# Reordering one trip of the scan pipeline: interleaved VectorE chains, the skip product on GpSimd, earlier state update, later dispatch and shared add

A Trainium2 kernel in raw Bass, reviewed for correctness before it was run.

## The reference

~~~python
import numpy as np
import jax
import jax.numpy as jnp
def _softmax(x, axis=-1):
    return jax.nn.softmax(x, axis=axis)
def _gelu(x):
    return jax.nn.gelu(x, approximate=True)
def _silu(x):
    return jax.nn.silu(x)
def _sigmoid(x):
    return jax.nn.sigmoid(x)
def _layernorm(x, axis=-1, eps=1e-05):
    m = jnp.mean(x, axis=axis, keepdims=True)
    v = jnp.var(x, axis=axis, keepdims=True)
    return (x - m) / jnp.sqrt(v + eps)
def _scatter_add(tgt, idx, src, axis=0):
    return tgt.at[idx].add(src)
def _segment_sum(src, seg, n):
    return jax.ops.segment_sum(src, seg, n)
kernel_name = 'mk_seq_postln_d1_jaxref_r8_6560d0'
def setup_inputs(seed: int=0):
    np.random.seed(seed)
    _w = jnp.asarray
    def _L0_attn_setup():
        import jax, jax.numpy as jnp
        import numpy as np
        D_MODEL = 128
        D_STATE = 128
        D_CONV = 4
        EXPAND = 2
        HEADDIM = 64
        D_INNER = EXPAND * D_MODEL
        NHEADS = D_INNER // HEADDIM
        CONV_DIM = D_INNER + 2 * D_STATE
        D_IN_PROJ = 2 * D_INNER + 2 * D_STATE + NHEADS
        EPS = 1e-05
        B, L = (2, 512)
        key = jax.random.key(seed)
        ks = jax.random.split(key, 8)
        return {'x': jax.random.normal(ks[0], (B, L, D_MODEL), dtype=jnp.float32), 'in_proj_w': jax.random.normal(ks[1], (D_MODEL, D_IN_PROJ), dtype=jnp.float32) * 0.02, 'conv_w': jax.random.normal(ks[2], (D_CONV, CONV_DIM), dtype=jnp.float32) * 0.2, 'conv_b': jnp.zeros((CONV_DIM,), dtype=jnp.float32), 'norm_w': jnp.ones((D_INNER,), dtype=jnp.float32), 'out_proj_w': jax.random.normal(ks[3], (D_INNER, D_MODEL), dtype=jnp.float32) * 0.02, 'dt_bias': jax.random.normal(ks[4], (NHEADS,), dtype=jnp.float32) * 0.1, 'A_log': jax.random.normal(ks[5], (NHEADS,), dtype=jnp.float32) * 0.1, 'D': jnp.ones((NHEADS,), dtype=jnp.float32)}
    _L0_attn_in = _L0_attn_setup()
    def _L0_ffn_setup():
        import jax, jax.numpy as jnp
        import numpy as np
        D_MODEL = 128
        HIDDEN = 256
        E_ROUTED = 14
        E_SHARED = 2
        TOP_K = 2
        EPS = 1e-09
        RMS_EPS = 1.1920929e-07
        def _ffn(xn, rw, W1, W2):
            ms = jnp.mean(xn * xn, axis=-1, keepdims=True)
            h = xn * jax.lax.rsqrt(ms + RMS_EPS) * rw
            return jax.nn.silu(h @ W1) @ W2
        key = jax.random.key(seed)
        ks = jax.random.split(key, 9)
        B, T = (2, 128)
        x = jax.random.normal(ks[0], (B, T, D_MODEL), dtype=jnp.float32)
        router_w = jax.random.normal(ks[1], (D_MODEL, E_ROUTED), dtype=jnp.float32) * 0.006
        rms_w = jnp.ones((E_ROUTED, D_MODEL), dtype=jnp.float32)
        w1 = jax.random.normal(ks[2], (E_ROUTED, D_MODEL, HIDDEN), dtype=jnp.float32) * 0.02
        w2 = jax.random.normal(ks[3], (E_ROUTED, HIDDEN, D_MODEL), dtype=jnp.float32) * 0.02
        rms_w_s = jnp.ones((E_SHARED, D_MODEL), dtype=jnp.float32)
        w1_s = jax.random.normal(ks[4], (E_SHARED, D_MODEL, HIDDEN), dtype=jnp.float32) * 0.02
        w2_s = jax.random.normal(ks[5], (E_SHARED, HIDDEN, D_MODEL), dtype=jnp.float32) * 0.02
        return {'x': x, 'router_w': router_w, 'rms_w': rms_w, 'w1': w1, 'w2': w2, 'rms_w_s': rms_w_s, 'w1_s': w1_s, 'w2_s': w2_s}
    _L0_ffn_in = _L0_ffn_setup()
    _d = {'L0_attn_x': _L0_attn_in['x'], 'L0_attn_in_proj_w': _L0_attn_in['in_proj_w'], 'L0_attn_conv_w': _L0_attn_in['conv_w'], 'L0_attn_conv_b': _L0_attn_in['conv_b'], 'L0_attn_norm_w': _L0_attn_in['norm_w'], 'L0_attn_out_proj_w': _L0_attn_in['out_proj_w'], 'L0_attn_dt_bias': _L0_attn_in['dt_bias'], 'L0_attn_A_log': _L0_attn_in['A_log'], 'L0_attn_D': _L0_attn_in['D'], 'L0_ffn_router_w': _L0_ffn_in['router_w'], 'L0_ffn_rms_w': _L0_ffn_in['rms_w'], 'L0_ffn_w1': _L0_ffn_in['w1'], 'L0_ffn_w2': _L0_ffn_in['w2'], 'L0_ffn_rms_w_s': _L0_ffn_in['rms_w_s'], 'L0_ffn_w1_s': _L0_ffn_in['w1_s'], 'L0_ffn_w2_s': _L0_ffn_in['w2_s']}
    _x0 = _d['L0_attn_x']
    _d['L0_attn_x'] = jax.random.normal(jax.random.fold_in(jax.random.key(seed), 1), (8, 1024, 128), dtype=_x0.dtype)
    del _x0
    return _d
def reference(L0_attn_x, L0_attn_in_proj_w, L0_attn_conv_w, L0_attn_conv_b, L0_attn_norm_w, L0_attn_out_proj_w, L0_attn_dt_bias, L0_attn_A_log, L0_attn_D, L0_ffn_router_w, L0_ffn_rms_w, L0_ffn_w1, L0_ffn_w2, L0_ffn_rms_w_s, L0_ffn_w1_s, L0_ffn_w2_s):
    def _L0_attn_ref(x, in_proj_w, conv_w, conv_b, norm_w, out_proj_w, dt_bias, A_log, D):
        import jax, jax.numpy as jnp
        import numpy as np
        D_MODEL = 128
        D_STATE = 128
        D_CONV = 4
        EXPAND = 2
        HEADDIM = 64
        D_INNER = EXPAND * D_MODEL
        NHEADS = D_INNER // HEADDIM
        CONV_DIM = D_INNER + 2 * D_STATE
        D_IN_PROJ = 2 * D_INNER + 2 * D_STATE + NHEADS
        EPS = 1e-05
        B, L = (2, 512)
        Bb, Ll, _ = x.shape
        zxbcdt = jnp.einsum('bld,df->blf', x, in_proj_w)
        z, xBC, dt = jnp.split(zxbcdt, [D_INNER, D_INNER + CONV_DIM], axis=-1)
        xp = jnp.pad(xBC, ((0, 0), (D_CONV - 1, 0), (0, 0)))
        y_conv = conv_b
        for k in range(D_CONV):
            y_conv = y_conv + xp[:, k:k + Ll, :] * conv_w[D_CONV - 1 - k]
        xBC = jax.nn.silu(y_conv)
        x_part, B_part, C_part = jnp.split(xBC, [D_INNER, D_INNER + D_STATE], axis=-1)
        x_heads = x_part.reshape(Bb, Ll, NHEADS, HEADDIM)
        dt = jax.nn.softplus(dt + dt_bias)
        A = -jnp.exp(A_log)
        state0 = jnp.zeros((Bb, NHEADS, HEADDIM, D_STATE), dtype=x.dtype)
        def scan_fn(state, inp):
            dt_t, x_t, B_t, C_t = inp
            decay = jnp.exp(A[None, :] * dt_t)
            state = state * decay[:, :, None, None]
            state = state + (x_t * dt_t[:, :, None])[..., None] * B_t[:, None, None, :]
            y_t = jnp.einsum('bhpn,bn->bhp', state, C_t)
            return (state, y_t)
        _, y_acc = jax.lax.scan(scan_fn, state0, (dt.transpose(1, 0, 2), x_heads.transpose(1, 0, 2, 3), B_part.transpose(1, 0, 2), C_part.transpose(1, 0, 2)))
        y = y_acc.transpose(1, 0, 2, 3).reshape(Bb, Ll, D_INNER)
        y = y + x_part * jnp.repeat(D, HEADDIM)[None, None, :]
        g = y * jax.nn.silu(z)
        g = g * jax.lax.rsqrt(jnp.mean(g ** 2, axis=-1, keepdims=True) + EPS) * norm_w
        return jnp.einsum('bld,df->blf', g, out_proj_w)
    def _L0_ffn_ref(x, router_w, rms_w, w1, w2, rms_w_s, w1_s, w2_s):
        import jax, jax.numpy as jnp
        import numpy as np
        D_MODEL = 128
        HIDDEN = 256
        E_ROUTED = 14
        E_SHARED = 2
        TOP_K = 2
        EPS = 1e-09
        RMS_EPS = 1.1920929e-07
        def _ffn(xn, rw, W1, W2):
            ms = jnp.mean(xn * xn, axis=-1, keepdims=True)
            h = xn * jax.lax.rsqrt(ms + RMS_EPS) * rw
            return jax.nn.silu(h @ W1) @ W2
        B, T, D = x.shape
        N = B * T
        xf = x.reshape(N, D)
        gates = jax.nn.softmax(xf @ router_w, axis=-1)
        top_v, top_i = jax.lax.top_k(gates, TOP_K)
        masked = jnp.zeros_like(gates).at[jnp.arange(N)[:, None], top_i].set(top_v)
        masked = masked / (masked.sum(axis=-1, keepdims=True) + EPS)
        routed = jax.vmap(lambda rw_, W1_, W2_: _ffn(xf, rw_, W1_, W2_))(rms_w, w1, w2)
        routed_out = jnp.einsum('end,ne->nd', routed, masked)
        shared = jax.vmap(lambda rw_, W1_, W2_: _ffn(xf, rw_, W1_, W2_))(rms_w_s, w1_s, w2_s).sum(0)
        return (routed_out + shared).reshape(B, T, D)
    x = L0_attn_x
    x = _layernorm(x + _L0_attn_ref(x, L0_attn_in_proj_w, L0_attn_conv_w, L0_attn_conv_b, L0_attn_norm_w, L0_attn_out_proj_w, L0_attn_dt_bias, L0_attn_A_log, L0_attn_D), axis=-1)
    x = _layernorm(x + _L0_ffn_ref(x, L0_ffn_router_w, L0_ffn_rms_w, L0_ffn_w1, L0_ffn_w2, L0_ffn_rms_w_s, L0_ffn_w1_s, L0_ffn_w2_s), axis=-1)
    return x
_drawn_inputs = setup_inputs
def setup_inputs(seed=0):
    import zlib
    import numpy as np
    out = dict(_drawn_inputs(seed))
    spreads = {'L0_attn_conv_b': (0.0, 0.1),
     'L0_attn_norm_w': (1.0, 0.2),
     'L0_attn_D': (1.0, 0.595),
     'L0_ffn_rms_w': (1.0, 0.6),
     'L0_ffn_rms_w_s': (1.0, 0.6)}
    factors = {'L0_attn_dt_bias': 64.0, 'L0_attn_A_log': 200.0}
    for name, (base, spread) in spreads.items():
        noise = np.random.default_rng([zlib.crc32(name.encode()), seed]).standard_normal(out[name].shape)
        drawn = base * np.exp(spread * noise) if base else spread * noise
        out[name] = jnp.asarray(drawn.astype(out[name].dtype))
    for name, factor in factors.items():
        out[name] = (out[name] * factor).astype(out[name].dtype)
    return out
~~~

## The kernel before

This version passed the check below.

Parts that the change does not touch are left out, as marked.

~~~python
from contextlib import ExitStack
import concourse.bass as bass
from concourse import mybir
F32 = mybir.dt.float32
F32R = mybir.dt.float32r
BF16 = mybir.dt.bfloat16
I32 = mybir.dt.int32
U32 = mybir.dt.uint32
ET = mybir.EngineType
ALU = mybir.AluOpType
ACT = mybir.ActivationFunctionType
AX = mybir.AxisListType
P = 128
BANK = 512
TAPS = 4
TOP_K = 2
LN_EPS = 1e-5
RMS_EPS = 1.1920929e-07
GATE_EPS = 1e-9
A_FLOOR = -200.0
LOG1P_TERMS = 8
class Queue:
    def __init__(self, name, counts):
        self.name, self.steps, self.seen, self.counts = name, [], {}, counts
    def put(self, make, after=(), signal=None, by=1):
        waits = []
        for done in after:
            if done is not None and self.seen.get(done[0], 0) < done[1]:
                self.seen[done[0]] = done[1]
                waits.append(done)
        token = None
        if signal is not None:
            self.counts[signal] = self.counts.get(signal, 0) + by
            token = (signal, self.counts[signal])
        self.steps.append((waits, make, signal, by))
        return token
    def play(self, engine, semaphores):
        for waits, make, signal, by in self.steps:
            for name, value in waits:
                engine.wait_ge(semaphores[name], value)
            made = make(engine)
            if signal is not None:
                made.then_inc(semaphores[signal], by)
class Ring:
    def __init__(self, buffers):
        self.buffers, self.free, self.at = buffers, [()] * len(buffers), -1
    def take(self):
        self.at = (self.at + 1) % len(self.buffers)
        return self.at, self.buffers[self.at], self.free[self.at]
def mamba_moe(nc, xT_d, x_d, w_in_d, conv_w_d, conv_b_d, norm_w_d, w_out_d, dt_bias_d, a_log_d,
              d_skip_d, router_d, rms_w_d, w1_d, w2_d, out_d):
    D = xT_d.shape[0]
    TOK = xT_d.shape[1]
    NB = 8
    NC = TOK // P
    CPB = NC // NB
    NT = NC // 4
    TPB = NT // NB
    NH = dt_bias_d.shape[1]
    DI = norm_w_d.shape[1] * P
    HD = DI // NH
    NBLK = conv_b_d.shape[1]
    NE = w1_d.shape[1] // (2 * P)
    NR = router_d.shape[1]
    HB = 2
    W = 4 * P
    REGION = TOK + P
    SLOT_TILES = -(-(TOP_K * TOK // P + NR - 1) // 8) * 8
    NOWHERE = TOP_K * TOK
    dispatched = nc.dram_tensor("dispatched", [(NR + 1) * REGION, D + 1], F32, kind="Internal").ap()
    returned = nc.dram_tensor("returned", [TOP_K * TOK, D], F32, kind="Internal").ap()
    counts = {}
    pe, act, dve, pool, sp = (Queue(n, counts) for n in ("pe", "act", "dve", "pool", "sp"))
    with ExitStack() as ctx:
        def sb(name, shape, dt=F32):
            return ctx.enter_context(nc.sbuf_tensor(name, shape, dt))
        xT = sb("xT", [P, TOK])
        x = sb("x", [P, NC, D])
        w_in = sb("w_in", [P, w_in_d.shape[1]])
        conv_w = sb("conv_w", [P, NBLK, TAPS])
        conv_b = sb("conv_b", [P, NBLK])
        norm_w = sb("norm_w", [P, DI // P])
        w_out = sb("w_out", [P, DI // P, D])
        dt_bias = sb("dt_bias", [P, NH])
        a_log = sb("a_log", [P, NH])
        d_skip = sb("d_skip", [P, NH])
        router = sb("router", [P, P])
        rms_w = sb("rms_w", [P, NE])
# ... lines 89 to 105 left out
        a_lo = sb("a_lo", [P, NC, NH], F32R)
        into = sb("into", [P, NC, NH])
        outof = sb("outof", [P, NC, NH])
        whole = sb("whole", [P, NC, NH])
# ... lines 110 to 113 left out
        raw = [sb(f"raw{i}", [P, TAPS - 1 + W]) for i in range(3)]
        tail = sb("tail", [P, NBLK, TAPS - 1])
        xbcT_area = sb("xbcT_area", [P, 2, NBLK, W])
        xbcT = [xbcT_area[:, i] for i in range(2)]
        w2_routed = xbcT_area[:].rearrange("p n k i -> p (n k i)")[:, 0:NR * HB * D].rearrange("p (e f) -> p e f", e=NR)
        zs = [sb(f"zs{i}", [P, DI]) for i in range(3)]
        xb = [sb(f"xb{i}", [P, DI + P]) for i in range(4)]
        gram = [sb(f"gram{i}", [P, P]) for i in range(2)]
        mix = [sb(f"mix{i}", [P, NH, P]) for i in range(2)]
        xdt = [sb(f"xdt{i}", [P, DI + HD]) for i in range(2)]
        xend = [sb(f"xend{i}", [P, DI]) for i in range(2)]
        xskip = sb("xskip", [P, DI])
        state = [sb(f"state{i}", [P, DI]) for i in range(2)]
        state_kept = sb("state_kept", [P, DI])
        y_carried = sb("y_carried", [P, DI])
        y_inside = sb("y_inside", [P, DI])
        g = [sb(f"g{i}", [P, DI]) for i in range(2)]
# ... lines 131 to 141 left out
        ROW = D + 1
# ... lines 143 to 161 left out
        banks = [ctx.enter_context(nc.psum_tensor(f"bank{i}", [P, BANK], F32)) for i in range(8)]
        act_banks, dve_banks = Ring(banks[0:3]), Ring(banks[3:6])
        proj_bank, down_bank = banks[6], banks[7]
        bank_free = {"proj": (), "down": ()}
        GROUPS = SLOT_TILES // 4
# ... lines 167 to 187 left out
        xT_in[0] = load(sp, xT[:, 0:span], xT_d[:, 0:span], "xT0_loaded")
        params = [load(act, t if n == "router" else t[:], d, f"{n}_loaded") for n, t, d in (
            ("dt_bias", dt_bias, dt_bias_d), ("a_log", a_log, a_log_d), ("d_skip", d_skip, d_skip_d),
            ("conv_w", conv_w, conv_w_d), ("conv_b", conv_b, conv_b_d), ("norm_w", norm_w, norm_w_d),
            ("w_out", w_out, w_out_d), ("router", router[:, 0:NR], router_d), ("rms_w", rms_w, rms_w_d))]
        (dt_bias_in, a_log_in, d_skip_in, conv_w_in, conv_b_in, norm_w_in, w_out_in, router_in,
         rms_w_in) = params
        for b in range(NB):
# ... lines 196 to 203 left out
        def const(make, after=()):
            return pool.put(make, after=after, signal="consts")
        m1 = const(lambda e: e.memset(ones[:], 1.0))
        const(lambda e: e.memset(neg_half[:], -0.5))
# ... lines 208 to 237 left out
        def steps_of(c0, c1):
# ... lines 239 to 268 left out
            d = dve.put(lambda e: e.tensor_tensor(a_lo[:, cut, :], al, a_hi[:, cut, :].bitcast(F32), ALU.subtract), [d], "dt")
            for lhs, dst in ((upto, into), (beyond, outof), (ones, whole)):
                i, bank, free = act_banks.take()
                s_ps = bank[:, 0:n * NH]
# ... lines 273 to 280 left out
        def arows_of(c, steps):
            for buf, part in zip(arow[c % len(arow)], (a_hi, a_lo)):
                arow_done[c] = pool.put(lambda e, buf=buf, part=part: e.tensor_tensor(buf[:], upto[:].unsqueeze(1).to_broadcast([P, NH, P]),
                                                                                      part[:, c, :].bitcast(F32).unsqueeze(2).to_broadcast([P, NH, P]), ALU.mult),
                                        [steps[0], consts, arow_free[c % len(arow)]], "arow")
# ... lines 286 to 294 left out
            act_banks.free[i] = (a,)
            return a
        raw_free = {}
        tail_done = {}
        xbc_done = {}
        xbc_read = {}
        conv_in, conv_sum = {}, {}
        def conv_project(u):
            t, k = divmod(u, NBLK)
            b, r, o = t // TPB, raw[u % len(raw)], xbcT[t % 2]
            free_r = raw_free.get(u - len(raw), ())
            if t % TPB == 0:
                halo = pool.put(lambda e: e.memset(r[:, 0:TAPS - 1], 0.0), free_r, "halo")
            else:
                halo = pool.put(lambda e: e.tensor_copy(r[:, 0:TAPS - 1], tail[:, k, :]), [*free_r, tail_done[k]], "halo")
            i, bank, free = act_banks.take()
            m = pe.put(lambda e: e.matmul(bank[:], w_in[:, DI + k * P:DI + (k + 1) * P], xT[:, t * W:(t + 1) * W], start=True, stop=True),
                       [xT_in[b], w_in_in, *free], "xbc")
            a = act.put(lambda e: e.activation(r[:, TAPS - 1:], bank[:], ACT.Copy), [m, *free_r], "xbc_raw")
            a2 = act.put(lambda e: e.activation(o[:, k, :], bank[:], ACT.Identity, scale=conv_w[:, k, 0:1], bias=conv_b[:, k:k + 1]),
                         [conv_w_in, conv_b_in, xbc_read.get((t - 2, k))], "xbc_raw")
            act_banks.free[i] = (a2,)
            conv_in[u] = (a, a2, halo)
        def conv_taps(u):
            t, k = divmod(u, NBLK)
            r, o = raw[u % len(raw)], xbcT[t % 2]
            a, d, halo = conv_in[u]
            tail_done[k] = pool.put(lambda e: e.tensor_copy(tail[:, k, :], r[:, W:W + TAPS - 1]), [a, halo], "tail")
            for n in range(TAPS - 1):
                d = dve.put(lambda e, n=n: e.scalar_tensor_tensor(o[:, k, :], r[:, n:n + W], conv_w[:, k, TAPS - 1 - n:TAPS - n], o[:, k, :], ALU.mult, ALU.add),
                            [d, halo], "conv")
            raw_free[u] = (d, tail_done[k])
            conv_sum[u] = d
        def conv_silu(u):
            t, k = divmod(u, NBLK)
            o = xbcT[t % 2]
            xbc_done[t, k] = act.put(lambda e: e.activation(o[:, k, :], o[:, k, :], ACT.Silu), [conv_sum[u]], "xbc_silu")
        zs_free = [None] * len(zs)
        def z_of(c):
            i, bank, free = act_banks.take()
            s = c % len(zs)
            m = pe.put(lambda e: e.matmul(bank[:, 0:DI], xT[:, c * P:(c + 1) * P], w_in[:, 0:DI], start=True, stop=True),
                       [xT_in[c // CPB], w_in_in, *free], "z")
            a = act.put(lambda e: e.activation(zs[s][:], bank[:, 0:DI], ACT.Silu), [m, zs_free[s]], "z_silu")
            act_banks.free[i] = (a,)
            return a
        free_xb, free_gram, free_mix, free_xdt, free_xend, free_xskip, free_y = ([()] * 2 for _ in range(7))
        state_done = {}
        state_read = {}
        g_free = [()] * len(g)
        heads = lambda ap: ap.rearrange("p (h e) -> p h e", h=NH)
        per_head = lambda s: s.unsqueeze(2).to_broadcast([P, NH, HD])
        def sum_squares(dst, src, after):
            i, buf, free = squares.take()
            a = act.put(lambda e: e.activation(buf[:, 0:src.shape[1]], src, ACT.Square, accum_out=dst), [after, *free], "squares")
            squares.free[i] = (a,)
            return a
        chunk = {}
        def turn_xb(c):
            t, at = c // 4, (c % 4) * P
            o, buf = xbcT[t % 2], xb[c % len(xb)]
            i, bank, free = act_banks.take()
            for k in range(3):
                m = pe.put(lambda e, k=k: e.transpose(bank[:, k * P:(k + 1) * P], o[:, k, at:at + P], ident[:]), [xbc_done[t, k], consts, *free], "token_major")
            a = act.put(lambda e: e.activation(buf[:], bank[:, 0:3 * P], ACT.Copy), [m, *chunk.get(c - len(xb), {}).get("xb_free", ())], "xb")
            act_banks.free[i] = (a,)
            if c % 4 == 3:
                for k in range(2):
                    xbc_read[t, k] = m
            chunk[c] = dict(xb=a)
        def gram_and_state_add(c, cs):
            i, bank, free = dve_banks.take()
            if c < NC:
                t, at = c // 4, (c % 4) * P
                o = xbcT[t % 2]
                m = pe.put(lambda e: e.matmul(bank[:, DI:DI + P], o[:, 2, at:at + P], o[:, 3, at:at + P], start=True, stop=True), [xbc_done[t, 2], xbc_done[t, 3], *free], "gram")
                if c % 4 == 3:
                    xbc_read[t, 2] = m
                chunk[c]["gram"] = (bank, m, i)
            if cs >= 0:
                h, buf = cs % 2, xb[cs % len(xb)]
                m = pe.put(lambda e: e.matmul(bank[:, 0:DI], buf[:, DI:DI + P], xend[h][:], start=True, stop=True), [chunk[cs]["xend"], chunk[cs]["xb"], *free], "state_add")
                free_xend[h] = (m,)
                if c < NC:
                    chunk[c]["gram"] = (bank, m, i)
                chunk[cs]["xb_free"] = (*chunk[cs].get("xb_free", ()), m)
                chunk[cs]["add"] = (bank, m, i)
        def outputs(c):
            t, at, h = c // 4, (c % 4) * P, c % 2
            o = xbcT[t % 2]
            i, bank, free = dve_banks.take()
            for k in range(NH):
                m = pe.put(lambda e, k=k: e.matmul(bank[:, k * HD:k * HD + P], mix[h][:, k, :], xdt[h][:, k * HD:k * HD + P], start=True, stop=True),
                           [chunk[c]["mix"], chunk[c]["xdt"], *free], "y_inside")
            free_mix[h] = (m,)
            free_xdt[h] = (m, chunk[c]["xend"])
            if c % CPB:
                m = pe.put(lambda e: e.matmul(bank[:, DI:2 * DI], o[:, 3, at:at + P], state[(c - 1) % 2][:], start=True, stop=True), [state_done[c - 1]], "y_carried")
                state_read[c - 1] = (*state_read.get(c - 1, ()), m)
            if c % 4 == 3:
                xbc_read[t, 3] = m
            chunk[c]["out"] = (bank, m, i)
        def masked_gram(c):
            bank, m, i = chunk[c]["gram"]
            d = dve.put(lambda e: e.tensor_tensor(gram[c % 2][:], bank[:, DI:DI + P], upto[:], ALU.mult), [m, *free_gram[c % 2], consts], "gram_masked")
            chunk[c]["gram_masked"] = d
            dve_banks.free[i] = (d,)
        def next_state(c):
            bank, m, i = chunk[c]["add"]
            before = state_read.get(c - 2, ())
            if c % CPB == 0:
                d = dve.put(lambda e: e.tensor_copy(state[c % 2][:], bank[:, 0:DI]), [m, *before], "state")
            else:
                d = dve.put(lambda e: e.tensor_tensor(state[c % 2][:], bank[:, 0:DI], state_kept[:], ALU.add), [m, kept[c], *before], "state")
            state_done[c] = d
            dve_banks.free[i] = (d,)
        kept = {}
        def keep_state(c):
            if c % CPB:
                kept[c] = pool.put(lambda e: e.tensor_tensor(heads(state_kept[:]), heads(state[(c - 1) % 2][:]), per_head(whole[:, c, :]), ALU.mult), [state_done[c - 1], head[1], rest[1]], "state_kept")
                state_read[c - 1] = (*state_read.get(c - 1, ()), kept[c])
        def scale_x(c):
            h, xv = c % 2, heads(xb[c % len(xb)][:, 0:DI])
            d = dve.put(lambda e: e.tensor_tensor(heads(xdt[h][:, 0:DI]), xv, per_head(dt[:, c, :]), ALU.mult), [chunk[c]["xb"], consts, *free_xdt[h]], "xdt")
            chunk[c]["xdt"] = d
            chunk[c]["xend"] = dve.put(lambda e: e.tensor_tensor(heads(xend[h][:]), heads(xdt[h][:, 0:DI]), per_head(outof[:, c, :]), ALU.mult), [d, head[1], rest[1], *free_xend[h]], "xend")
            chunk[c]["xb_free"] = (d,)
        def mixing(c):
            slot, h = c % len(decay), c % 2
            d = dve.put(lambda e: e.tensor_tensor(mix[h][:], decay[slot], gram[h][:].unsqueeze(1).to_broadcast([P, NH, P]), ALU.mult),
                        [dec[c], chunk[c]["gram_masked"], *free_mix[h]], "mix")
            decay_free[slot] = d
            free_gram[h] = (d,)
            chunk[c]["mix"] = d
        def gate_y(c):
            bank, m, i = chunk[c]["out"]
            px = dve.put(lambda e: e.tensor_tensor(heads(xskip[:]), heads(xb[c % len(xb)][:, 0:DI]), per_head(d_skip[:]), ALU.mult), [d_skip_in, chunk[c]["xb"]], "xskip")
            chunk[c]["xb_free"] = (*chunk[c]["xb_free"], px)
            if c % CPB:
                dve.put(lambda e: e.tensor_tensor(heads(y_carried[:]), heads(bank[:, DI:2 * DI]), per_head(into[:, c, :]), ALU.mult), [m], "y")
            d = dve.put(lambda e: e.tensor_tensor(y_inside[:], bank[:, 0:DI], xskip[:], ALU.add), [m, px], "y")
            dve_banks.free[i] = (d,)
            if c % CPB:
                d = dve.put(lambda e: e.tensor_tensor(y_inside[:], y_carried[:], y_inside[:], ALU.add), [d], "y")
            gi, zi = c % len(g), c % len(zs)
            d = dve.put(lambda e: e.tensor_tensor(g[gi][:], y_inside[:], zs[zi][:], ALU.mult), [d, zt[c], *g_free[gi]], "gated")
            zs_free[zi] = d
            gated[c] = d
        gT_free = [None, None]
        gT_done = {}
        def pow_of(dst, src, mul, add, after, signal, keep=None):
            base = dst if keep is None else keep
            one = pool.put(lambda e: e.tensor_scalar(base, src, mul, add, ALU.mult, ALU.add), after, signal)
            return pool.put(lambda e: e.tensor_tensor(dst, base, neg_half[:, 0:src.shape[1]], ALU.pow), [one], signal)
        def turn_g(c):
            gi = c % len(g)
            chunk[c]["g_ss"] = sum_squares(g_ss[:, c:c + 1], g[gi][:], gated[c])
            i, bank, free = act_banks.take()
            for k in range(DI // P):
                m = pe.put(lambda e, k=k: e.transpose(bank[:, k * P:(k + 1) * P], g[gi][:, k * P:(k + 1) * P], ident[:]), [gated[c], *free], "gT")
            g_free[gi] = (m, chunk[c]["g_ss"])
            a = act.put(lambda e: e.activation(gT[c % 2][:].rearrange("p k i -> p (k i)"), bank[:, 0:DI], ACT.Copy), [m, gT_free[c % 2]], "gT_copied")
            act_banks.free[i] = (a,)
            gT_done[c] = a
        def project(c):
            j = c % 4
            for k in range(DI // P):
                m = pe.put(lambda e, k=k: e.matmul(proj_bank[:, j * D:(j + 1) * D], gT[c % 2][:, k, :], w_out[:, k, :], start=(k == 0), stop=(k == DI // P - 1)),
                           [gT_done[c], w_out_ready, *bank_free["proj"]], "out_proj")
            gT_free[c % 2] = m
            if j == 3:
                projected[c // 4] = m
                g_rs_done[c // 4] = pow_of(g_rs[:, c - 3:c + 1], g_ss[:, c - 3:c + 1], 1.0 / DI, LN_EPS, [chunk[c]["g_ss"]], "g_rs")
        projected, g_rs_done, stats = {}, {}, {}
        def residual(t):
            c0, m, rs = 4 * t, projected[t], g_rs_done[t]
            for n in range(4):
                d = dve.put(lambda e, n=n: e.scalar_tensor_tensor(x[:, c0 + n, :], proj_bank[:, n * D:(n + 1) * D], g_rs[:, c0 + n:c0 + n + 1], x[:, c0 + n, :], ALU.mult, ALU.add), [m, rs, x_in[c0 // CPB]], "residual")
            bank_free["proj"] = (d,)
            stats[t] = ln_stats(t, d)
# ... lines 475 to 502 left out
        def target_rows(t):
            buf = rows[t % 2]
            targets[t] = pool.put(lambda e: e.iota(buf[:, :, :, D:ROW].bitcast(I32).rearrange("p k c o -> p k (c o)"), pattern=[[TOK, TOP_K], [P, 4]], base=4 * t * P, channel_multiplier=1), rows_free[t % 2], "row_targets")
        def feed(t):
            c0, cut, buf, rs = 4 * t, slice(4 * t, 4 * t + 4), rows[t % 2], x_rs_done[t]
            rq_done[t] = dve.put(lambda e: e.tensor_tensor(x_rq[:, cut], x_ms[:, cut], x_rs[:, cut], ALU.mult), [rs], "x_rq")
            for k in range(TOP_K):
                for c in range(c0, c0 + 4):
                    a = act.put(lambda e, k=k, c=c: e.activation(buf[:, k, c - c0, 0:D], x[:, c, :], ACT.Copy, scale=x_rs[:, c:c + 1]), [rs, *rows_free[t % 2]], "xn")
                if k == 0:
                    xn_done[t] = a
            last_xn[t] = [a]
        def turn_x(t):
            i, bank, free = act_banks.take()
# ... lines 517 to 570 left out
        row_done = {}
        def dispatch(t, n0, n1):
            for n in range(n0, n1):
                k, c = divmod(n, 4)
                s = pool.put(lambda e, n=n, k=k, c=c: e.indirect_dma_start(dispatched, bass.IndirectOffsetOnAxis(ap=row_u[t % 2][:, n:n + 1], axis=0), rows[t % 2][:, k, c, :], None),
                             [row_done[t], *last_xn[t], targets[t]], f"dispatched{t % 2}", 16)
            if n1 == 4 * TOP_K:
                rows_free[t % 2] = (*rows_free[t % 2], s)
                row_u_free[t % 2] = (s,)
                last_scatter[t] = s
        hid_free = [()] * len(hid)
        hid_done = {}
        acc_done = {}
        def scale_w1(w1, nos, loaded):
            for n, k in enumerate(nos):
                made = dve.put(lambda e, n=n, k=k: e.tensor_scalar(w1[:, n], w1[:, n], rms_w[:, k:k + 1], None, ALU.mult), [loaded, rms_w_in], "w1_scaled")
            return made
        def shared_hidden(t, u):
            e_no, k = divmod(u, HB)
            h = (4 * t + u) % len(hid)
            i, bank, free = act_banks.take()
            m = pe.put(lambda e: e.matmul(bank[:], w1_shared[:, e_no, k * P:(k + 1) * P], xnT[t % 2][:], start=True, stop=True),
                       [w1s_ready, expert_in[t], *free], "hidden")
            a = act.put(lambda e: e.activation(hid[h][:], bank[:], ACT.Silu), [m, *hid_free[h]], "hidden_silu")
            act_banks.free[i] = (a,)
            hid_done[t] = a
            if u == (NE - NR) * HB - 1:
                xnT_free[t % 2] = (*xnT_free[t % 2], m)
        def shared_down(t, c):
            n = (NE - NR) * HB
            for u in range(n):
                e_no, k = divmod(u, HB)
                m = pe.put(lambda e, u=u, e_no=e_no, k=k: e.matmul(down_bank[:, c * P:(c + 1) * P], hid[(4 * t + u) % len(hid)][:, c * P:(c + 1) * P], w2_shared[:, e_no, k, :], start=(u == 0), stop=(u == n - 1)),
                           [hid_done[t], w2_in, *bank_free["down"]], "down")
            if c == 3:
                for u in range(n):
                    hid_free[(4 * t + u) % len(hid)] = (m,)
                acc_done[t] = dve.put(lambda e: e.tensor_tensor(x[:, 4 * t:4 * t + 4, :], down_bank[:].rearrange("p (c d) -> p c d", c=4), x[:, 4 * t:4 * t + 4, :], ALU.add), [m, *last_xn[t]], "shared_added")
                bank_free["down"] = (acc_done[t],)
        def gate_weights():
            best = top_v[:, :, 0:1]
            d = dve.put(lambda e: e.tensor_tensor(gexp[:], logits[:], best.to_broadcast([P, NC, NR]), ALU.subtract), [logits_done[NT - 1]], "gate")
            d = dve.put(lambda e: e.tensor_tensor(pick_v[:], top_v[:, :, 0:TOP_K], best.to_broadcast([P, NC, TOP_K]), ALU.subtract), [], "gate")
            a = act.put(lambda e: e.activation(gexp[:], gexp[:], ACT.Exp), [d], "gate_exp")
            a = act.put(lambda e: e.activation(pick_v[:], pick_v[:], ACT.Exp), [], "gate_exp")
            d = dve.put(lambda e: e.tensor_reduce(gsum[:], gexp[:], AX.X, ALU.add), [a], "gate")
            d = dve.put(lambda e: e.reciprocal(gsum[:], gsum[:]), [d], "gate")
            d = dve.put(lambda e: e.tensor_tensor(pick_v[:], pick_v[:], gsum[:].unsqueeze(2).to_broadcast([P, NC, TOP_K]), ALU.mult), [d], "gate")
            d = dve.put(lambda e: e.tensor_reduce(gden[:], pick_v[:], AX.X, ALU.add), [d], "gate")
            d = dve.put(lambda e: e.tensor_scalar(gden[:], gden[:], GATE_EPS, None, ALU.add), [d], "gate")
            d = dve.put(lambda e: e.reciprocal(gden[:], gden[:]), [d], "gate")
            return dve.put(lambda e: e.tensor_tensor(pick_v[:], pick_v[:], gden[:].unsqueeze(2).to_broadcast([P, NC, TOP_K]), ALU.mult), [d], "gate")
        TP = SLOT_TILES // 8
        spare = mix[0][:].rearrange("p h i -> p (h i)")
        lower = carve(NR * NR).rearrange("p (a b) -> p a b", a=NR)
        is_past = carve(8 * NR)[0:TP, :].rearrange("p (n r) -> p n r", r=NR)
        is_in = carve(8 * NR)[0:TP, :].rearrange("p (n r) -> p n r", r=NR)
        end_row, tiles_of, tile_base, tile_end, row_base_all = (carve(NR) for _ in range(5))
        row_base = row_base_all[0:TP, :]
        fill_row = sb("fill_row", [P, NR], U32)
        count_i = sb("count_i", [P, NR], I32)
        tile_no = sb("tile_no", [TP, 8])
        tile_no_i = sb("tile_no_i", [TP, 8], I32)
        in_any = sb("in_any", [TP, 8])
        t_expert = sb("t_expert", [TP, 8])
        t_row = sb("t_row", [TP, 8])
        expert_reg = sb("expert_reg", [TP, 8], I32)
        row_reg = sb("row_reg", [TP, 8], I32)
        def tables():
            now = next_row[NT % 2]
            d0 = dve.put(lambda e: e.tensor_tensor(fill_row[:], now[:], first_row[:], ALU.add), [next_done[0]], "table")
            for n in range(NR):
                filled = pool.put(lambda e, n=n: e.indirect_dma_start(dispatched, bass.IndirectOffsetOnAxis(ap=fill_row[:, n:n + 1], axis=0), filler[:], None), [d0], "filled", 16)
            d = dve.put(lambda e: e.scalar_tensor_tensor(end_row[:], expert_no[:], -float(REGION), now[:], ALU.mult, ALU.add), [d0], "table")
            d = dve.put(lambda e: e.tensor_scalar(count_i[:], end_row[:], float(P - 1), None, ALU.add), [d], "table")
# ... lines 646 to 669 left out
        def load_regs(q, engine, name, table, n, after):
            def make(e):
                hi = NR - 1 if name == "expert" else NR * REGION
                _, vals = nc.values_load_multi_w_load_instructions(table[n // 8:n // 8 + 1, 0:8], engines=(engine,), min_val=0, max_val=hi, skip_runtime_bounds_check_because="worked out from counts")
                for j, v in enumerate(vals):
# ... lines 675 to 704 left out
        def routed_hidden(n2):
            i, bank, free = act_banks.take()
            for n in (2 * n2, 2 * n2 + 1):
                gr, b = n // 4, n % len(w1_now)
                for k in range(HB):
                    at = (n % 2 * HB + k) * P
                    m = pe.put(lambda e, at=at, k=k, b=b, gr=gr, n=n: e.matmul(bank[:, at:at + P], w1_now[b][:, k * P:(k + 1) * P], slotsT[gr % 2][:, n % 4 * P:(n % 4 + 1) * P], start=True, stop=True),
                               [w1_done[n], slotsT_done[gr], *free], "routed_hidden")
                w1_free[b] = (m,)
# ... lines 714 to 718 left out
        def routed_down(gr, tab):
# ... lines 720 to 722 left out
            for n in range(4 * gr, 4 * gr + 4):
                n2, j = n // 2, n % 4
                hb = n2 % len(hidden_r)
                for k in range(HB):
                    at = (n % 2 * HB + k) * P
                    m = pe.put(lambda e, n=n, k=k, at=at, hb=hb, j=j: e.matmul(bank[:, j * P:(j + 1) * P], hidden_r[hb][:, at:at + P], w2_routed[:, bass.ds(regs["pe", n], 1), k * D:(k + 1) * D].rearrange("p o f -> p (o f)"), start=(k == 0), stop=(k == HB - 1)),
                               [hr_done[n2], w2r_in[0], *free], "routed_down")
                hr_free[hb] = (m,)
# ... lines 731 to 733 left out
            for n in range(4):
                s = pool.put(lambda e, n=n: e.indirect_dma_start(returned, bass.IndirectOffsetOnAxis(ap=slots_in[sb_][:, n, D:ROW].bitcast(U32), axis=0), slots_out[b][:, n * P:(n + 1) * P], None, bounds_check=NOWHERE - 1, oob_is_err=False),
                             [d], f"returned{b}", 16)
            out_free[b] = (s,)
            slots_free[sb_] = (*slots_free[sb_], s)
            return s
        picked_free = [()] * len(picked)
        picked_done = {}
        def gather(t, done):
            b = t % len(picked)
            for k in range(TOP_K):
                src = returned[k * TOK + t * W:k * TOK + (t + 1) * W, :].rearrange("(c p) d -> p c d", p=P)
                s = sp.put(lambda e, k=k, src=src: e.dma_start(picked[b][:, k], src), [*done, *picked_free[b]], f"picked{b}", 16)
            picked_done[t] = s
        def finish(t, gate):
            b = t % len(picked)
            for k in range(TOP_K):
                for c in range(4 * t, 4 * t + 4):
                    d = dve.put(lambda e, c=c, k=k: e.scalar_tensor_tensor(x[:, c, :], picked[b][:, k, c % 4, :], pick_v[:, c, k:k + 1], x[:, c, :], ALU.mult, ALU.add),
                                [picked_done[t], gate, acc_done[t], d if k else None], "routed_added")
            picked_free[b] = (d,)
            stats[t] = ln_stats(t, d)
            ln_factor(t)
        def store(t):
            d = normalise(t, "x2")
            return sp.put(lambda e: e.dma_start(out_d[:, 4 * t:4 * t + 4, :], x[:, 4 * t:4 * t + 4, :]), [d], "stored", 16)
        tile_no_done = pool.put(lambda e: e.iota(tile_no_i[:], pattern=[[1, 8]], base=0, channel_multiplier=8), [], "consts")
        tile_no_done = pool.put(lambda e: e.tensor_copy(tile_no[:], tile_no_i[:]), [tile_no_done], "consts")
        head = steps_of(0, CPB)
        dec, zt, gated = {}, {}, {}
        for c in range(4):
            arows_of(c, head)
            dec[c] = decays_of(c)
        rest = steps_of(CPB, NC)
        w1s_ready = scale_w1(w1_shared, range(NR, NE), w1_in)
        w1r_ready, w2r_in, last_xn = [None], [None], {}
        AHEAD = 5
        def at(i, lo, n):
            return 0 <= i - lo < n
        for i in range(-AHEAD, NC + 32):
            def tile_at(n):
                t = (i - n) // 4
                return t if (i - n) % 4 == 0 and 0 <= t < NT else None
            def due(n, work):
                if tile_at(n) is not None:
                    work(tile_at(n))
            if at(i, 1, NC):
                zt[i - 1] = z_of(i - 1)
            if at(i, 0, NC):
                turn_xb(i)
            if 0 <= i + AHEAD < NT * NBLK:
                conv_project(i + AHEAD)
            if at(i, 20, NC):
                shared_down((i - 20) // 4, (i - 20) % 4)
            if at(i, 16, NC):
                shared_hidden((i - 16) // 4, (i - 16) % 4)
            if at(i, 4, NC):
                turn_g(i - 4)
            if at(i, 5, NC):
                project(i - 5)
            if i % 4 == 2 and 4 <= i + 2 < NC:
                for n in range(i + 2, i + 6):
                    dec[n] = decays_of(n)
            due(12, square_x)
            due(14, feed)
            due(15, turn_x)
            due(16, route)
            due(18, rank)
            if 0 <= i + AHEAD - 2 < NT * NBLK:
                conv_silu(i + AHEAD - 2)
            if at(i, 3, NC):
                keep_state(i - 3)
            due(10, ln_factor)
            due(13, rms_factor)
            due(14, target_rows)
            if 4 <= i + 7 < NC:
                arows_of(i + 7, head if i + 7 < CPB else rest)
            if at(i, 1, NC):
                masked_gram(i - 1)
            due(17, choose)
            due(19, rows_to_take)
            due(19, lambda t: dispatch(t, 0, 2))
            due(20, lambda t: dispatch(t, 2, 5))
            due(21, lambda t: dispatch(t, 5, 8))
            if at(i, 3, NC):
                next_state(i - 3)
                gate_y(i - 3)
            if at(i, 0, NC + 2):
                gram_and_state_add(i, i - 2)
            if at(i, 1, NC):
                mixing(i - 1)
                scale_x(i - 1)
            if at(i, 2, NC):
                outputs(i - 2)
            if 0 <= i + AHEAD - 1 < NT * NBLK:
                conv_taps(i + AHEAD - 1)
            due(8, residual)
            due(11, center)
            if i == NC + 3:
                w2r_in[0] = sp.put(lambda e: e.dma_start(w2_routed, w2_d[:, 0:NR * HB * D].rearrange("p (e f) -> p e f", e=NR)), [xbc_read[t, n] for n in range(NBLK) for t in (NT - 2, NT - 1)], "w2r_loaded", 16)
                w1r_in = sp.put(lambda e: e.dma_start(w1_routed, w1_v[:, 0:NR]), decay_free, "w1r_loaded", 16)
            if i == NC + 12:
                w1r_ready[0] = scale_w1(w1_routed, range(NR), w1r_in)
            if i == 4 * (NT - 1) + 22:
                tab = tables()
                slots_ready = (last_scatter[NT - 1], last_scatter[NT - 2], tab[0], filler_region)
        gate = gate_weights()
        for gr in range(4):
            fetch(gr, tab)
        turn_slots(0)
        for n in range(4):
            pick_w1(n, tab)
        routed_hidden(0)
        routed_hidden(1)
        tails = {}
        for gr in range(GROUPS):
            if gr + 1 < GROUPS:
                turn_slots(gr + 1)
                for n in range(4):
                    pick_w1(4 * (gr + 1) + n, tab)
                routed_hidden(2 * gr + 2)
                routed_hidden(2 * gr + 3)
            tails[gr % len(slots_out)] = routed_down(gr, tab)
            if gr + 4 < GROUPS:
                fetch(gr + 4, tab)
        done = list(tails.values())
        for t in range(3):
            gather(t, done)
        for t in range(NT + 1):
            if t + 3 < NT:
                gather(t + 3, done)
            if t < NT:
                finish(t, gate)
            if t:
                last = store(t - 1)
        sp.put(lambda e: e.nop(), [last])
        semaphores = {n: ctx.enter_context(nc.semaphore(n)) for n in counts}
# ... lines 871 to 881 left out
        def _(e):
            pool.play(e, semaphores)
        @block.tensor
        def _(e):
            pe.play(e, semaphores)
def kernel(**inputs):
# ... lines 888 to 902 left out
    arrays = {
# ... lines 904 to 911 left out
        "a_log": rows(a["L0_attn_A_log"]),
        "d_skip": rows(a["L0_attn_D"]),
        "router": a["L0_ffn_router_w"],
        "rms_w": rms.T,
# ... lines 916 to 920 left out
    args = [nc.dram_tensor(n + "_dram", v.shape, F32, kind="ExternalInput").ap() for n, v in arrays.items()]
    out = nc.dram_tensor("out_dram", (P, chunks, d), F32, kind="ExternalOutput").ap()
# ... lines 923 to 927 left out
~~~

## The change

The change aims to keep VectorE from stalling on its own results. The convolution taps, masked gram, input scaling, mixing and gating become generators, and `interleave` emits one instruction of each chain in turn, so that the waits of one chain are covered by the work of another. The product of x and the skip weights moves to GpSimd in `skip_x`, one trip before `gate_y` needs it. The state update, the kept state and the convolution's SiLU are issued earlier, while the row dispatch and the shared-expert add are issued later.

~~~diff
--- before.py
+++ after.py
@@ -322,8 +322,9 @@
             tail_done[k] = pool.put(lambda e: e.tensor_copy(tail[:, k, :], r[:, W:W + TAPS - 1]), [a, halo], "tail")
             for n in range(TAPS - 1):
                 d = dve.put(lambda e, n=n: e.scalar_tensor_tensor(o[:, k, :], r[:, n:n + W], conv_w[:, k, TAPS - 1 - n:TAPS - n], o[:, k, :], ALU.mult, ALU.add),
                             [d, halo], "conv")
+                yield
             raw_free[u] = (d, tail_done[k])
             conv_sum[u] = d
         def conv_silu(u):
             t, k = divmod(u, NBLK)
@@ -398,8 +399,9 @@
             bank, m, i = chunk[c]["gram"]
             d = dve.put(lambda e: e.tensor_tensor(gram[c % 2][:], bank[:, DI:DI + P], upto[:], ALU.mult), [m, *free_gram[c % 2], consts], "gram_masked")
             chunk[c]["gram_masked"] = d
             dve_banks.free[i] = (d,)
+            yield
         def next_state(c):
             bank, m, i = chunk[c]["add"]
             before = state_read.get(c - 2, ())
             if c % CPB == 0:
@@ -416,31 +418,43 @@
         def scale_x(c):
             h, xv = c % 2, heads(xb[c % len(xb)][:, 0:DI])
             d = dve.put(lambda e: e.tensor_tensor(heads(xdt[h][:, 0:DI]), xv, per_head(dt[:, c, :]), ALU.mult), [chunk[c]["xb"], consts, *free_xdt[h]], "xdt")
             chunk[c]["xdt"] = d
+            yield
             chunk[c]["xend"] = dve.put(lambda e: e.tensor_tensor(heads(xend[h][:]), heads(xdt[h][:, 0:DI]), per_head(outof[:, c, :]), ALU.mult), [d, head[1], rest[1], *free_xend[h]], "xend")
             chunk[c]["xb_free"] = (d,)
+            yield
         def mixing(c):
             slot, h = c % len(decay), c % 2
             d = dve.put(lambda e: e.tensor_tensor(mix[h][:], decay[slot], gram[h][:].unsqueeze(1).to_broadcast([P, NH, P]), ALU.mult),
                         [dec[c], chunk[c]["gram_masked"], *free_mix[h]], "mix")
             decay_free[slot] = d
             free_gram[h] = (d,)
             chunk[c]["mix"] = d
+            yield
+        def skip_x(c):
+            px = pool.put(lambda e: e.tensor_tensor(heads(xskip[:]), heads(xb[c % len(xb)][:, 0:DI]), per_head(d_skip[:]), ALU.mult), [d_skip_in, chunk[c]["xb"], *free_xskip], "xskip")
+            chunk[c]["xskip"] = px
+        free_xskip = []
         def gate_y(c):
             bank, m, i = chunk[c]["out"]
-            px = dve.put(lambda e: e.tensor_tensor(heads(xskip[:]), heads(xb[c % len(xb)][:, 0:DI]), per_head(d_skip[:]), ALU.mult), [d_skip_in, chunk[c]["xb"]], "xskip")
+            px = chunk[c]["xskip"]
             chunk[c]["xb_free"] = (*chunk[c]["xb_free"], px)
             if c % CPB:
-                dve.put(lambda e: e.tensor_tensor(heads(y_carried[:]), heads(bank[:, DI:2 * DI]), per_head(into[:, c, :]), ALU.mult), [m], "y")
+                dc = dve.put(lambda e: e.tensor_tensor(heads(y_carried[:]), heads(bank[:, DI:2 * DI]), per_head(into[:, c, :]), ALU.mult), [m], "y")
+                yield
             d = dve.put(lambda e: e.tensor_tensor(y_inside[:], bank[:, 0:DI], xskip[:], ALU.add), [m, px], "y")
+            free_xskip[:] = [d]
             dve_banks.free[i] = (d,)
+            yield
             if c % CPB:
                 d = dve.put(lambda e: e.tensor_tensor(y_inside[:], y_carried[:], y_inside[:], ALU.add), [d], "y")
+                yield
             gi, zi = c % len(g), c % len(zs)
             d = dve.put(lambda e: e.tensor_tensor(g[gi][:], y_inside[:], zs[zi][:], ALU.mult), [d, zt[c], *g_free[gi]], "gated")
             zs_free[zi] = d
             gated[c] = d
+            yield
         gT_free = [None, None]
         gT_done = {}
         def pow_of(dst, src, mul, add, after, signal, keep=None):
             base = dst if keep is None else keep
@@ -604,9 +618,12 @@
                            [hid_done[t], w2_in, *bank_free["down"]], "down")
             if c == 3:
                 for u in range(n):
                     hid_free[(4 * t + u) % len(hid)] = (m,)
-                acc_done[t] = dve.put(lambda e: e.tensor_tensor(x[:, 4 * t:4 * t + 4, :], down_bank[:].rearrange("p (c d) -> p c d", c=4), x[:, 4 * t:4 * t + 4, :], ALU.add), [m, *last_xn[t]], "shared_added")
+                down_made[t] = m
+        down_made = {}
+        def add_shared(t):
+                acc_done[t] = dve.put(lambda e: e.tensor_tensor(x[:, 4 * t:4 * t + 4, :], down_bank[:].rearrange("p (c d) -> p c d", c=4), x[:, 4 * t:4 * t + 4, :], ALU.add), [down_made[t], *last_xn[t]], "shared_added")
                 bank_free["down"] = (acc_done[t],)
         def gate_weights():
             best = top_v[:, :, 0:1]
             d = dve.put(lambda e: e.tensor_tensor(gexp[:], logits[:], best.to_broadcast([P, NC, NR]), ALU.subtract), [logits_done[NT - 1]], "gate")
@@ -767,8 +784,11 @@
         rest = steps_of(CPB, NC)
         w1s_ready = scale_w1(w1_shared, range(NR, NE), w1_in)
         w1r_ready, w2r_in, last_xn = [None], [None], {}
         AHEAD = 5
+        def interleave(chains):
+            while chains:
+                chains = [g for g in chains if next(g, g) is not g]
         def at(i, lo, n):
             return 0 <= i - lo < n
         for i in range(-AHEAD, NC + 32):
             def tile_at(n):
@@ -786,8 +806,10 @@
             if at(i, 20, NC):
                 shared_down((i - 20) // 4, (i - 20) % 4)
             if at(i, 16, NC):
                 shared_hidden((i - 16) // 4, (i - 16) % 4)
+            if 0 <= i + AHEAD - 2 < NT * NBLK:
+                conv_silu(i + AHEAD - 2)
             if at(i, 4, NC):
                 turn_g(i - 4)
             if at(i, 5, NC):
                 project(i - 5)
@@ -798,38 +820,40 @@
             due(14, feed)
             due(15, turn_x)
             due(16, route)
             due(18, rank)
-            if 0 <= i + AHEAD - 2 < NT * NBLK:
-                conv_silu(i + AHEAD - 2)
-            if at(i, 3, NC):
-                keep_state(i - 3)
             due(10, ln_factor)
             due(13, rms_factor)
             due(14, target_rows)
             if 4 <= i + 7 < NC:
                 arows_of(i + 7, head if i + 7 < CPB else rest)
-            if at(i, 1, NC):
-                masked_gram(i - 1)
+            chains = []
+            if at(i, 3, NC):
+                next_state(i - 3)
+            if at(i, 2, NC):
+                keep_state(i - 2)
             due(17, choose)
             due(19, rows_to_take)
-            due(19, lambda t: dispatch(t, 0, 2))
-            due(20, lambda t: dispatch(t, 2, 5))
-            due(21, lambda t: dispatch(t, 5, 8))
+            due(20, lambda t: dispatch(t, 0, 4))
+            due(21, lambda t: dispatch(t, 4, 8))
+            if at(i, 1, NC):
+                chains.append(masked_gram(i - 1))
+                chains.append(scale_x(i - 1))
             if at(i, 3, NC):
-                next_state(i - 3)
-                gate_y(i - 3)
+                chains.append(gate_y(i - 3))
+            interleave(chains)
             if at(i, 0, NC + 2):
                 gram_and_state_add(i, i - 2)
-            if at(i, 1, NC):
-                mixing(i - 1)
-                scale_x(i - 1)
+            chains = [mixing(i - 1)] if at(i, 1, NC) else []
+            if 0 <= i + AHEAD - 1 < NT * NBLK:
+                chains.append(conv_taps(i + AHEAD - 1))
+            interleave(chains)
             if at(i, 2, NC):
+                skip_x(i - 2)
                 outputs(i - 2)
-            if 0 <= i + AHEAD - 1 < NT * NBLK:
-                conv_taps(i + AHEAD - 1)
             due(8, residual)
             due(11, center)
+            due(23, add_shared)
             if i == NC + 3:
                 w2r_in[0] = sp.put(lambda e: e.dma_start(w2_routed, w2_d[:, 0:NR * HB * D].rearrange("p (e f) -> p e f", e=NR)), [xbc_read[t, n] for n in range(NBLK) for t in (NT - 2, NT - 1)], "w2r_loaded", 16)
                 w1r_in = sp.put(lambda e: e.dma_start(w1_routed, w1_v[:, 0:NR]), decay_free, "w1r_loaded", 16)
             if i == NC + 12:
~~~

## The check

The check is the build for the chip, then a run in the instruction-level simulator with its race detector on. The run must end, and the outputs must be finite and agree with the reference within bounds. The ways it can end:

A. it passes
B. a data race: two accesses to the same memory (SBUF, PSUM or DRAM) that nothing orders, a PSUM bank conflict among them
C. a semaphore race: a wait that different increments can meet, or an increment or clear that is not ordered with a wait and can change what the wait sees
D. deadlock or hang: instructions wait on each other for ever, whether the build finds the cycle, the simulator stops, or the run times out
E. NaN or inf turns up in an output or on the way
F. wrong values: finite, but they differ from the reference by more than the check allows
G. a read of memory that was never written or still holds another tile's data, or an access out of bounds
H. the build refuses the kernel: no space, an operand or instruction that the hardware rules do not allow, or a check of the builder such as low-precision accumulation
I. the chip stops the program with an error

## The review, before the run

**Deadlock.** Every token in an `after` list comes from a `put` made earlier in construction order, and each queue plays its steps in that order. Construction order is therefore a valid execution order unless a moved call looks up a token not yet made. The lookups that the moves touch include these:
- `keep_state(i - 2)` needs `state_done[i-3]`, which `next_state(i - 3)` has just set.
- `next_state(c)` at trip c+3 needs `kept[c]` (trip c+2) and `chunk[c]["add"]` (trip c+2).
- `gate_y(c)` at c+3 needs `chunk[c]["xskip"]` and `["out"]`, both from c+2.
- `gram_and_state_add(i, i - 2)` needs `xend` of i-2, from trip i-1.
- `conv_silu(u)` at trip u-3 needs `conv_sum[u]`, set when `interleave` exhausts `conv_taps(u)` at trip u-4.
- `add_shared(t)` at 4t+23 follows `shared_down(t, 3)` in that trip.

**Generators.** `next(g, g) is not g` keeps a chain that yields None and drops one that ends, so code after the last `yield` still runs. The comprehension's `g` does not touch the buffer list `g`. Locals captured by the lambdas are not rebound, and the tap loop binds `n=n`.

**xskip (one buffer, new writer).** GpSimd writes it after `d_skip_in`, `chunk[c]["xb"]` and `*free_xskip`. VectorE reads it under `[m, px]`. `gate_y(c-1)` sets `free_xskip[:] = [d]` at trip c+2, before `skip_x(c)` in that trip. Both directions are ordered. The semaphore `xskip` still has one incrementing engine. The operands are all SBUF, so the rule in the Trainium skill's "GPSIMD Engine Reference" that this engine has no PSUM access is kept.

**xb (four slots).** Its readers are xdt, state_add and now GpSimd. `px` joins `xb_free` in `gate_y(c)` at c+3, and `turn_xb(c+4)` reads that tuple at c+4.

**state and state_kept.** `keep_state(c)` waits for `state_done[c-1]`, so the previous reader of `state_kept` is finished. `next_state(c)` waits for `state_read[c-2]`, which holds `kept[c-1]` and the y_carried matmul, both recorded at trip c+1.

**PSUM, the place of least trust.** `next_state` and `masked_gram` read one bank, and each assigns `dve_banks.free[i]`. The last assignment used to be the state token and is now the gram_masked token. That token belongs to the later VectorE instruction, so it covers the earlier read by queue order, exactly as the old version covered `masked_gram` by the state token. `chunk[c]["gram"]` still carries state_add's token, so VectorE does not read while PE writes that bank.

Three banks suffice for the visible takes. The two banks taken at trip i are released at i+1 before that trip's `gram_and_state_add`. The hidden routing code keeps its position relative to those takes.

**xdt, xend, gram, mix (two slots each).** `scale_x(c)` at c+1 follows `outputs(c-2)` and state_add for c-2, both at trip c. `masked_gram(c)` at c+1 follows `mixing(c-2)` at c-1.

**Same-engine read after write.** The skill's "VectorE: DVE Perf Modes" says queue order alone does not make this safe. The chains still wait: xend on xdt, the y sum on the `y` count that includes y_carried, each tap on the previous one. `scale_x` now precedes `mixing`, but dt feeds the `a_lo` chain that VectorE has already waited through, and `outof` has `head[1], rest[1]`.

**down_bank and x.** `bank_free["down"]` is set at 4t+23, and the next `shared_down` comes at 4t+24. The add still waits for `last_xn[t]`.

**Dispatch.** There are still eight increments of 16 per tile. The final token is recorded at 4t+21, ahead of `target_rows(t+2)` and `feed(t+2)` at 4t+22.

**Numerics, space and shapes.** The same float32 product is formed on another engine, with the operand form `keep_state` already uses. There is no new buffer or semaphore. The remaining doubt is aliasing in unseen lines.

A 89%, B 5%, C 1%, D 1%, E 0.5%, F 1.5%, G 0.5%, H 1%, I 0.5%

Forecast: A.

## The result

The version failed with a data race.

~~~text
RaceCondition: Single-core race (core 0)
WRITE(y_inside) without proper synchronization with prior op READ(y_inside) which is DVE instruction #1312, but this WRITE is only synchronized with DVE instructions through #1311.
Prior Instruction I-6411 : DVE TensorTensor wait:S[squares]>=113 out=[dt.float32@g0_set:[[256, 128], [1, 256]]] in=[dt.float32@y_inside_set:[[256, 128], [1, 256]], dt.float32@zs2_set:[[256, 128], [1, 256]]] op=AluOpType.mult  update:S[gated]++1
Current Instruction I-6420 : DVE TensorTensor wait:S[xskip]>=64 out=[dt.float32@y_inside_set:[[256, 128], [1, 256]]] in=[dt.float32@bank5_set:[[512, 128], [1, 256]], dt.float32@xskip_set:[[256, 128], [1, 256]]] op=AluOpType.add  update:S[y]++1
~~~

## The repair

A later version passed the same check. Against the failing version:

~~~diff
--- before.py
+++ after.py
@@ -434,21 +434,21 @@
         def skip_x(c):
             px = pool.put(lambda e: e.tensor_tensor(heads(xskip[:]), heads(xb[c % len(xb)][:, 0:DI]), per_head(d_skip[:]), ALU.mult), [d_skip_in, chunk[c]["xb"], *free_xskip], "xskip")
             chunk[c]["xskip"] = px
         free_xskip = []
         def gate_y(c):
             bank, m, i = chunk[c]["out"]
             px = chunk[c]["xskip"]
             chunk[c]["xb_free"] = (*chunk[c]["xb_free"], px)
             if c % CPB:
-                dc = dve.put(lambda e: e.tensor_tensor(heads(y_carried[:]), heads(bank[:, DI:2 * DI]), per_head(into[:, c, :]), ALU.mult), [m], "y")
+                dc = dve.put(lambda e: e.tensor_tensor(heads(y_carried[:]), heads(bank[:, DI:2 * DI]), per_head(into[:, c, :]), ALU.mult), [m, gated.get(c - 1)], "y")
                 yield
-            d = dve.put(lambda e: e.tensor_tensor(y_inside[:], bank[:, 0:DI], xskip[:], ALU.add), [m, px], "y")
+            d = dve.put(lambda e: e.tensor_tensor(y_inside[:], bank[:, 0:DI], xskip[:], ALU.add), [m, px, gated.get(c - 1)], "y")
             free_xskip[:] = [d]
             dve_banks.free[i] = (d,)
             yield
             if c % CPB:
                 d = dve.put(lambda e: e.tensor_tensor(y_inside[:], y_carried[:], y_inside[:], ALU.add), [d], "y")
                 yield
             gi, zi = c % len(g), c % len(zs)
             d = dve.put(lambda e: e.tensor_tensor(g[gi][:], y_inside[:], zs[zi][:], ALU.mult), [d, zt[c], *g_free[gi]], "gated")
             zs_free[zi] = d
~~~

## Why

**What the change removed.** In the passing version the skip product ran on VectorE inside `gate_y`: `px = dve.put(... "xskip")`, then `d = dve.put(... y_inside ... [m, px], "y")`. That `px` came after the previous chunk's `gated` product in the same queue. Waiting for it proved that every earlier VectorE instruction was finished, including the last read of `y_inside`. No list named that read; the wait on `px` covered it by side effect.

The change makes `px` a `pool.put` in `skip_x`. The list `[m, px]` reads the same but now waits for PE and GpSimd. GpSimd's own wait, `*free_xskip`, reaches back only to the previous chunk's first `y_inside` sum.

**Which chunk.** There is one `xskip` increment per chunk from c = 0, so `S[xskip]>=64` is c = 63 (8 × 1024 tokens / 128 gives NC = 64). The prior read writes `g0` and reads `zs2`: 62 % 2 = 0 and 62 % 3 = 2, so it is `gated` of c = 62.

At trip 65 `masked_gram` and `scale_x` are out of range, so `gate_y(62)` is the only chain. Its four VectorE instructions are consecutive. With `gated` at #1312, the second `y_inside` sum is #1311. `gated` waits for that sum through `d`, which is why the queue counts as synchronized "through #1311".

At trip 66 `gate_y(63)` runs.
- Its `m` comes from `outputs(63)`, whose visible waits (mix, xdt, state and the release of the bank) precede #1312.
- `next_state(63)` waits for state_add and `kept[63]`, which rest on `xend` of trip 64 and `state_done[62]`. Both are earlier than #1312.
- `turn_g(62)` makes PE and ACT wait for `gated[62]`, but by the tool message nothing returned that to VectorE in time.

So the write to `y_inside` is not ordered after its last reader.

**Why earlier chunks are covered.** While the convolution runs (trips up to 59), the second tap waits for the first, which follows `gated` in the queue. At trips 61 to 64, `xend` waits for `xdt` and is emitted one place before the first `y_inside` sum. Both are accidental fences, and both have run out by trip 66. For c = 62 the visible lines show no fence. The statistics behind `residual(14)` or `choose` may provide one, but those lines are left out.

**Repair.** `gated.get(c - 1)` enters two lists. The hazard is on `y_inside`, so the entry on the `y_inside` sum is the one that states the dependency. It is the only one emitted when `c % CPB` is 0.

For other chunks, including 63, the entry on `y_carried` emits the wait first. `Queue.put` then drops the repeat, because `self.seen` already holds that value. `y_carried` itself did not need it, since `gated` of the previous chunk already waits for the last read of `y_carried`. The `y_inside` entry alone should order this write (not run).

This is a cure: the queue waits for the reader's own completion count. At c = 0, `gated.get(-1)` is None and is skipped.

**Unrelated.** The moved `keep_state`, `next_state`, `conv_silu`, `dispatch` and `add_shared` are unchanged by the repair, and the repaired version passed. The interleaving is not needed to explain the race: moving the skip product alone removes the fence. That move by itself was not run.

## On a chip

Harm is not shown. The Trainium skill's "VectorE: DVE Perf Modes" measures stale data for a read after a write with no wait and says one intervening VectorE instruction removes it; this is a write after a read, which no page measures, and by the code at least `next_state(63)` and `y_carried` of chunk 63 stand between the two. Damage therefore looks unlikely, but the missing order is real and nothing was run on a chip.

## The review in hindsight

The miss is in the paragraph on the same engine: "The chains still wait: xend on xdt, the y sum on the `y` count that includes y_carried, each tap on the previous one." It checked reads after writes only, and never asked who last read `y_inside` before the next chunk overwrites it. `y_inside` is a single buffer, yet it has no entry of its own.

The xskip paragraph came within a line of the fault. It noted that "VectorE reads it under `[m, px]`" and concluded "Both directions are ordered." That holds for `xskip`. It did not ask what else the wait on `px` had been ordering while `px` was a VectorE token.

The code shows it: `free_xskip[:] = [d]` holds the first sum, and in chunk 62 the `gated` read comes two instructions later. Following the waits into trip 66, where taps, `scale_x` and `mixing` have all ended, leaves no fence behind that read in the visible lines. The review checked the lookups of the moved calls but did not follow the waits through the drain trips of the pipeline. Its findings on `xskip`, `xb`, the state and the banks agree with the repaired version passing without changes to them.

## What to carry to other kernels

When an instruction moves to another engine, list every consumer that waited for its token and ask what that wait also proved about earlier work on the old engine. Check write after read on every single-buffered temporary, on the same engine too, and give the last reader's token to the next writer explicitly. Repeat the check at the last trips of a software pipeline, where neighbouring stages have ended and their waits no longer serve as accidental fences.
